# Graph convolution with residual, then a gated mixture of experts

A Trainium2 kernel in raw Bass, and a series of changes to it. Each change is traced through the code, then its result is given.

The kernel counts edges per pair of nodes in windows on TensorE, copies the counts from `ps_w` to SBUF on ScalarE, and moves them by DMA into the matrices `a_t`. TensorE multiplies the rectified hidden features `r_sb` by `a_t`, adding up ten source tiles in the five banks of `ps_g`, which ScalarE copies to `g_sb` and `y_tile` multiplies by `w2_sb`. VectorE adds the degree times `b2_sb` and the `y_tile` result to `x_sb`, takes the statistics with which ScalarE normalises each tile, and later adds the gated expert products. The engines run separate programs, ordered only by semaphores such as `g_done`, `g_out`, `y_done`, `xb_ready` and `x1_ready`. The eight PSUM banks are reused through views, so waits guard banks as well as data.

## The inputs

The reference program's inputs, by name, type and shape:

~~~text
x: float32 [1250, 512]
src: int32 [40000]
dst: int32 [40000]
L0_gnn_W1: float32 [512, 256]
L0_gnn_b1: float32 [256]
L0_gnn_W2: float32 [256, 512]
L0_gnn_b2: float32 [512]
L0_ffn_W_gate: float32 [512, 8]
L0_ffn_b_gate: float32 [8]
L0_ffn_W_thr: float32 [512, 1]
L0_ffn_b_thr: float32 [1]
L0_ffn_W_exp: float32 [8, 512, 512]
L0_ffn_b_exp: float32 [8, 512]
~~~

## The kernel

This version passes the check below. Parts that the changes do not touch are left out, as marked.

~~~python
from contextlib import ExitStack
import concourse.bass as bass
from concourse import mybir
ALU = mybir.AluOpType
ACT = mybir.ActivationFunctionType
AX_X = mybir.AxisListType.X
F32 = mybir.dt.float32
F16 = mybir.dt.float16
I32 = mybir.dt.int32
I16 = mybir.dt.int16
ds = bass.ds
LN_EPS = 1e-5
MAX_THRESHOLD = 0.25
WSCALE = 64.0
def gnn_moe(nc, x, src, dst, W1, b1, W2, b2, Wg, bg, Wt, bt, We, be, out):
    N, D = x.shape
    C = W1.shape[1]
    NE = src.shape[0]
    EXP = We.shape[0]
    TILES = 10
    R = N // TILES
    KD = D // 128
    KC = C // 128
    EP = 125
    GJ = 4
    ROWS = NE // (EP * GJ)
    CH = ROWS * GJ
    WIN = 12
    HI = 10
    LO = 125
    SW = HI * LO
    POS = WIN * HI
    SEG = 126
    SEGS = 2
    HOT = SEGS * SEG
    REC = 2 * SEGS
    SHIFT = 128 - SEG
    NG = 54
    NV = 2 * NG
    CAP = 6
    RINGS = 5
    LAG = 5
    SUM_LAG = 7
    FIXED = ((1, 2, (6, 6)), (2, 1, (4, 4)), (3, 1, (6,)), (4, 1, (5,)), (5, 1, (4,)))
    LOOP = ((1, (5, 5), 0), (2, (4, 4), 0), (3, (6,), 11), (4, (5,), 9), (5, (4,), 7), (10, (6,), 5), (13, (5,), 4),
            (30, (4,), 3), (NG - 1, (3,), 2), (NG, (2,), 0))
    FRONT = max(behind for g, parts, behind in LOOP)
    PADS = max(n * sum(parts) for end, n, parts in FIXED) + 2 * max(sum(parts) + behind for g, parts, behind in LOOP)
    CHUNKS = FRONT + CH + PADS
    WORD = 4096
    ROUND = 12582912.0
    G1 = EXP + 1
    BANK = 512
# ... lines 54 to 57 left out
    with ExitStack() as ctx:
        def sb(name, shape, dt=F32):
            return ctx.enter_context(nc.sbuf_tensor(name, shape, dt))
        def sem(name):
            return ctx.enter_context(nc.semaphore(name))
        ps_g = ctx.enter_context(nc.psum_tensor("ps_g", [128, 5 * BANK], F32))
        ps_w = [ctx.enter_context(nc.psum_tensor(f"ps_w{i}", [128, BANK], F32)) for i in range(2)]
        ps_a = ctx.enter_context(nc.psum_tensor("ps_a", [128, BANK], F32))
        g_view = ps_g[:, 0:KC * SW].rearrange("p (c s) -> p c s", c=KC)
        RING = 4
# ... lines 68 to 71 left out
        YS = len(ps_y)
        ps_first = ps_exp + [ps_w[0][0:R, :], ps_a[0:R, :], ps_w[1][0:R, :]]
        FIRST_AT = (0, 1, 2, 3, 4, 5, 6, 0, 1, 4)
        FILL_AT = TILES - RING
        PAIRS = TILES // 2
        UNITS = PAIRS * (EXP - 1)
        H = D // 2
        ps_y4 = [ps_g[:, 4 * BANK:5 * BANK], ps_g[:, 3 * BANK:4 * BANK], ps_a[:, :], ps_w[1][:, :]]
        ps_x3 = [ps_g[:, 2 * BANK:3 * BANK], ps_g[:, 0:BANK], ps_g[:, BANK:2 * BANK]]
        Y_AFTER = (1, 4, 6, 7)
        X_AFTER = (3, 8, 9)
        ps_spare = ps_w[0]
        BLOCKS = 7
# ... lines 85 to 89 left out
        TABLE = (NV - 4) * POS + SEG
        PIECE = 700
        PIECES = -(-TABLE // PIECE)
        PIECES_AHEAD = 5
# ... lines 94 to 139 left out
        HOTS = 8
# ... lines 141 to 147 left out
        XTS = 4
# ... lines 149 to 162 left out
        KB = 3 * EXP
# ... lines 164 to 170 left out
        W_GROUPS = ((0, 4), (4, 8), (8, TILES))
# ... lines 172 to 174 left out
        S_SLOTS = 3
# ... lines 176 to 217 left out
        ends_ready, wrows_ready, wtab_ready = sem("ends_ready"), sem("wrows_ready"), sem("wtab_ready")
        ln1_mean, ln1_squares, ln1_std, ln1_rstd = sem("ln1_mean"), sem("ln1_squares"), sem("ln1_std"), sem("ln1_rstd")
        w1_mean, w1_ready = sem("w1_mean"), sem("w1_ready")
        r_scaled, b1_ready, b2_done, b2_ready = sem("r_scaled"), sem("b1_ready"), sem("b2_done"), sem("b2_ready")
        x_turned, x_t_ready = sem("x_turned"), sem("x_t_ready")
        r_done, r_ready = sem("r_done"), sem("r_ready")
        hot_ready = [sem(f"hot_ready{p}") for p in range(2)]
        hot_used = sem("hot_used")
        win_done, win_out = sem("win_done"), sem("win_out")
        win_moved = [sem(f"win_moved{q}") for q in range(RINGS)]
        pool_moved = [sem(f"pool_moved{q}") for q in range(RINGS)]
        a_summed = sem("a_summed")
        g_done = sem("g_done")
        we_hi_done, we_lo_done = sem("we_hi_done"), sem("we_lo_done")
        wg_hi_done, wg_lo_done = sem("wg_hi_done"), sem("wg_lo_done")
        deg_done, deg_ready = sem("deg_done"), sem("deg_ready")
        g_out, y_done, xb_ready, x1_ready = sem("g_out"), sem("y_done"), sem("xb_ready"), sem("x1_ready")
        ln2_stats, ln2_mv, ln2_std, ln2_rstd = sem("ln2_stats"), sem("ln2_mv"), sem("ln2_std"), sem("ln2_rstd")
        ln2_shift = sem("ln2_shift")
# ... lines 237 to 243 left out
                                                           sem("s_lo_done"))
        t_added, wb_hi_done, wb_lo_done = sem("t_added"), sem("wb_hi_done"), sem("wb_lo_done")
        product_done = sem("product_done")
        mask_ready, be_hi_done, be_ready, bias_zeroed = sem("mask_ready"), sem("be_hi_done"), sem("be_ready"), sem("bias_zeroed")
        w_hi_done, w_3_ready, w_turned, w_t_ready, bias_done = (sem("w_hi_done"), sem("w_3_ready"), sem("w_turned"),
                                                                sem("w_t_ready"), sem("bias_done"))
        ln1_warm = sem("ln1_warm")
        CONSTS = 9
        SLOTS = TILES
        SLOT_STEPS = 2
        SLOTTED = 13
        RSTD_AT = {1: 0, 4: 1, 8: 2, 12: 3, 16: 4}
        MOMENTS_AHEAD = 4
        POOL_MOVES = 8
        LATE_PIECES = 14
        turn_bank = [ps_g[:, (3 + k) * BANK:(4 + k) * BANK] for k in range(2)]
        r_bank = [ps_g[0:R, (1 + k) * BANK:(1 + k) * BANK + C] for k in range(2)]
        mean_bank = ps_g[:, 2 * BANK:2 * BANK + C]
        G_PARTS = ((0, 1), (1, 5), (5, TILES))
        SUMS_AT = {9: 0, 10: 1, 11: 2}
        tokens = [slice(i * R, (i + 1) * R) for i in range(TILES)]
        def windows_of(g):
            return (2 * g,) if g in (0, 1, NG - 1) else (2 * g, 2 * g + 1)
        def row_of(v):
            return WIN * (v // 2) if v < 4 else WIN * (v - 2)
        def fixed_of(g):
            n, parts = next(((n, parts) for end, n, parts in FIXED if g < end), (0, ()))
            return n, tuple((s, m) for s in range(len(windows_of(g))) for m in parts)
        def loop_of(g):
            parts = next(parts for end, parts, behind in LOOP if g < end)
            return tuple((s, m) for s in range(len(windows_of(g))) for m in parts)
        def size_of(parts):
            return sum(m for s, m in parts if s == 0)
        def stage_of(g):
            return g + sum(n for end, n, parts in FIXED if end <= g)
        def last_step_of(g):
            return g + sum(n for end, n, parts in FIXED if end <= g + 1)
        def hot_at(stage, p):
            return 2 * (stage % 4) + p
        def group_rows(fill, *rows):
            a = 0
            for end, parts, behind in LOOP:
                n, ahead = sum(parts), fixed_of(a)[0] * size_of(fixed_of(a)[1])
                value_of = {"add_a": (n - 1) / 2.0 - CH - ahead, "add_b": (n - 1) / 2.0 - CH - ahead - behind, "first_b": float(behind),
                            "inv": 1.0 / n, "size": float(n * REC * WORD), "base": float((FRONT + CH + ahead) * REC * (WORD + 1))}
                for row, name in rows:
                    fill(row, value_of[name], a, end)
                a = end
        def behind_of(g):
            return next(behind for end, parts, behind in LOOP if g < end)
        def table_part(g):
            return -(-(row_of(windows_of(g)[-1]) * HI + SEG) // PIECE)
        MOVES, MOVED, MOVED_BY, LAST = [], [], {}, {}
        total, total_pool = [0] * RINGS, [0] * RINGS
        MOVED_POOL, MOVED_POOL_BY = [], {}
# ... lines 299 to 316 left out
        def by_pool(g, s):
            return s == 1 and g >= POOL_MOVES
        def move(eng, g, strip, begun):
            q = g % RINGS
            landed = pool_moved[q] if by_pool(g, strip) else win_moved[q]
            for s, a, z, tile, at in MOVES[g]:
                if s == strip:
                    if tile > begun[0]:
                        begun[0] = tile
                        eng.wait_ge(g_done, tile - 2)
                        eng.wait_ge(a_summed, max(tile - 3, 1))
                    eng.dma_start(a_t[tile % 3][at:at + z - a, :].rearrange("p (h l) -> p h l", h=HI),
                                  counts[q][SHIFT + a * HI:SHIFT + z * HI, s * LO:(s + 1) * LO]).then_inc(landed, 16)
        def moved(eng, tile):
            for q in range(RINGS):
                eng.wait_ge(win_moved[q], MOVED_BY[tile][q])
                if MOVED_POOL_BY[tile][q]:
                    eng.wait_ge(pool_moved[q], MOVED_POOL_BY[tile][q])
        PRODUCT, READ = {}, {}
# ... lines 336 to 342 left out
        def expert_of(u):
            return 1 + u // PAIRS
        block = ctx.enter_context(nc.Block())
        @block.sync
        def _(sp):
            sp.dma_start(dst_i[:, :, :], dst.rearrange("(g j e) -> g j e", j=GJ, e=EP)).then_inc(dst_in, 16)
            sp.dma_start(src_i[:, :, :], src.rearrange("(g j e) -> g j e", j=GJ, e=EP)).then_inc(src_in, 16)
            for j in range(TILES // 2):
                if j == 1:
                    sp.dma_start(w1_sb[:, :, :], W1.rearrange("(k p) c -> p k c", p=128)).then_inc(w1_in, 16)
                sp.dma_start(x_sb[0:112, 2 * j:2 * j + 2, :],
                             x[2 * j * R:(2 * j + 2) * R, :].rearrange("(t p) d -> p t d", p=R)[0:112, :, :]).then_inc(x_in[j], 16)
            sp.dma_start(b1_all[:, :], b1.partition_broadcast(R)).then_inc(b1_in, 16)
            sp.dma_start(b1_col[:, :], b1.rearrange("(c p) -> p c", p=128), allow_slow_non_contiguous=True).then_inc(b1_in, 16)
            def load_expert(e):
                sp.dma_start(stage[e % 2][:, :].rearrange("p (k f) -> p k f", k=KD),
                             We[e, :, :].rearrange("(k p) f -> p k f", p=128)).then_inc(we_in[e % 2], 16)
            sp.dma_start(w2_sb[:, :, :], W2.rearrange("(k p) c -> p k c", p=128)).then_inc(w2_in, 16)
            sp.dma_start(b2_sb[:, :], b2.partition_broadcast(R)).then_inc(b2_in, 16)
            sp.dma_start(wg_sb[:, :, 0:EXP], Wg.rearrange("(k p) c -> p k c", p=128)).then_inc(wg_in, 16)
            sp.dma_start(wg_sb[:, :, EXP:G1], Wt.rearrange("(k p) c -> p k c", p=128),
                         allow_slow_non_contiguous=True).then_inc(wg_in, 16)
            sp.dma_start(bg_sb[:, 0:EXP], bg.partition_broadcast(R)).then_inc(bg_in, 16)
            sp.dma_start(bg_sb[:, EXP:G1], bt.partition_broadcast(R)).then_inc(bg_in, 16)
            load_expert(0)
            load_expert(1)
            begun = [2]
            for g in range(NG):
                sp.wait_ge(win_out, g + 1)
                move(sp, g, 0, begun)
                if g < POOL_MOVES:
                    move(sp, g, 1, begun)
            sp.wait_ge(we_lo_done, 1)
            load_expert(2)
            sp.wait_ge(y_done, TILES)
            for r in range(3):
                sp.dma_start(be_in3[r * EXP:(r + 1) * EXP, :], be[:, :]).then_inc(be_in, 16)
            for e in range(3, EXP):
                sp.wait_ge(wb_lo_done, BLOCKS * (e - 2))
                load_expert(e)
            for u in range(UNITS - PAIRS, UNITS):
                for name, i in (("P3", 2 * (u % PAIRS)), ("P4", 2 * (u % PAIRS) + 1)):
                    sp.wait_ge(acc_step, READ[name, u])
                    sp.dma_start(out[i * R:i * R + 112, :], x_sb[0:112, i, :]).then_inc(out_sent, 16)
            sp.wait_ge(out_sent, 32 * TILES)
        @block.gpsimd
        def _(pool):
            nc.gpsimd.memset(ident[:, :], 0.0).then_inc(const_base, 1)
            nc.gpsimd.memset(ones[:, :], 1.0).then_inc(const_ready, 1)
            nc.gpsimd.memset(eps[:, :], LN_EPS).then_inc(const_ready, 1)
            nc.gpsimd.iota(base_row[:, 0:4], pattern=[[WIN, 2], [2 * N, 2]], base=0, channel_multiplier=0,
                           allow_small_or_imprecise_dtypes=True).then_inc(const_ready, 1)
            nc.gpsimd.iota(base_row[:, 4:NV], pattern=[[WIN, NV - 4]], base=2 * WIN, channel_multiplier=0,
                           allow_small_or_imprecise_dtypes=True).then_inc(const_ready, 1)
            nc.gpsimd.iota(last_row[:, 0:4], pattern=[[WIN, 2], [2 * N, 2]], base=WIN - 1, channel_multiplier=0,
                           allow_small_or_imprecise_dtypes=True).then_inc(const_ready, 1)
            nc.gpsimd.iota(last_row[:, 4:NV], pattern=[[WIN, NV - 4]], base=3 * WIN - 1, channel_multiplier=0,
                           allow_small_or_imprecise_dtypes=True).then_inc(const_ready, 1)
            nc.gpsimd.iota(places_all[:, 0:PIECE], pattern=[[1, PIECE]], base=0, channel_multiplier=0,
                           allow_small_or_imprecise_dtypes=True).then_inc(places_ready, 1)
            nc.gpsimd.iota(piece_base[:, :], pattern=[[PIECE, PIECES]], base=0, channel_multiplier=0,
                           allow_small_or_imprecise_dtypes=True).then_inc(places_ready, 1)
# ... lines 405 to 413 left out
            def fill(row, value, a, z):
                nc.gpsimd.memset(row[:, a:z], value).then_inc(rows_ready, 1)
# ... lines 416 to 465 left out
        def _(act):
            def load_rest(k, a, z):
                act.dma_start(x_sb[112:R, a:z, :], x.rearrange("(t p) d -> p t d", p=R)[112:R, a:z, :]).then_inc(x_rest[k], 16)
            act.wait_ge(const_ready, 2)
            nc.scalar.activation(std1[:, 0:1], eps[0:R, :], ACT.Sqrt).then_inc(ln1_warm, 1)
            def moments(i):
                act.wait_ge(x_in[i // 2], 16)
                act.wait_ge(x_rest[min(i // 2, 1)], 16)
                nc.scalar.activation(moment_out[:, :], x_sb[:, i, :], ACT.Copy, scale=-1.0 / D,
                                     accum_out=minus_mean1[:, i:i + 1]).then_inc(ln1_mean, 1)
                act.wait_ge(ln1_mean, i + 1)
                nc.scalar.activation(moment_out[:, :], x_sb[:, i, :], ACT.Square, bias=minus_mean1[:, i:i + 1], scale=1.0,
                                     accum_out=squares1[:, i:i + 1]).then_inc(ln1_squares, 1)
                act.wait_ge(ln1_squares, i + 1)
                nc.scalar.activation(std1[:, i:i + 1], squares1[:, i:i + 1], ACT.Sqrt, bias=eps[0:R, :], scale=1.0 / D).then_inc(ln1_std, 1)
            def turned(i):
                act.wait_ge(x_turned, i + 1)
                if i >= XTS:
                    act.wait_ge(r_done, i - XTS + 1)
                nc.scalar.activation(x_t[i % XTS][:, :, :], turn_bank[i % 2].rearrange("p (k t) -> p k t", k=KD)[:, :, 0:R],
                                     ACT.Copy).then_inc(x_t_ready, 1)
            def rectified(i):
                act.wait_ge(r_done, i + 1)
                act.wait_ge(ln1_rstd, i // 2 + 1)
                nc.scalar.activation(r_sb[:, i, :], r_bank[i % 2], ACT.Copy, scale=rstd1[:, i:i + 1]).then_inc(r_scaled, 1)
            def block_out(g):
                q = g % RINGS
                if g >= RINGS:
                    act.wait_ge(win_moved[q], MOVED[g - RINGS])
                    if MOVED_POOL[g - RINGS]:
                        act.wait_ge(pool_moved[q], MOVED_POOL[g - RINGS])
                act.wait_ge(win_done, g + 1)
                cols = LO * len(windows_of(g))
                nc.scalar.activation(counts[q][:, 0:cols], ps_w[g % 2][:, 0:cols], ACT.Copy).then_inc(win_out, 1)
            def table(k):
                a, z = k * PIECE, min((k + 1) * PIECE, TABLE)
                nc.scalar.activation(places_all[:, a:z], places_all[:, 0:z - a], ACT.Identity, bias=piece_base[:, k:k + 1],
                                     scale=1.0).then_inc(places_ready, 1)
            def bias_sides():
                act.wait_ge(b1_in, 32)
                nc.scalar.activation(b1_all[:, :], b1_all[:, :], ACT.Copy, scale=-1.0).then_inc(b1_ready, 1)
                for c in range(KC):
                    nc.scalar.activation(b1_wide[:, c, :], ones[:, 0:R], ACT.Copy, scale=b1_col[:, c:c + 1]).then_inc(b1_ready, 1)
            load_rest(0, 0, 2)
            load_rest(1, 2, TILES)
# ... lines 511 to 513 left out
            act.wait_ge(self_base, 2)
            act.wait_ge(const_ready, CONSTS)
            for a in (0, WIN):
                at = LO if a == 0 else 2 * LO + WIN
                nc.scalar.activation(self_lo[0:2 * WIN, at:at + WIN], ident[0:2 * WIN, a:a + WIN], ACT.Copy).then_inc(self_ready, 1)
            key_view = keys[:, FRONT * REC:(FRONT + CH) * REC].rearrange("p (c t) -> p c t", t=REC)
            act.wait_ge(keys_turned, 1)
            nc.scalar.activation(key_view[:, :, 0:2], ps_w[0][0:EP, 0:CH].unsqueeze(2).broadcast_to([EP, CH, 2]),
                                 ACT.Copy).then_inc(keys_placed, 1)
            moments(0)
            act.wait_ge(keys_turned, 2)
            nc.scalar.activation(key_view[:, :, 2:REC], ps_w[1][0:EP, 0:CH].unsqueeze(2).broadcast_to([EP, CH, 2]),
                                 ACT.Copy).then_inc(keys_placed, 1)
            turned(0)
            turned(1)
# ... lines 529 to 548 left out
            def high_blocks(e, n):
                w = stage[e % 2][:, :].rearrange("p (k f) -> p k f", k=KD)
                hi = wb_hi[e % 2]
                if n == 0:
# ... lines 553 to 555 left out
                    if e > 2:
                        act.wait_ge(product_done, PRODUCT["P4", PAIRS * (e - 2) - 1])
                    nc.scalar.activation(hi[:, B11, :, :], w[:, 0:2, 0:H], ACT.Copy, scale=WSCALE).then_inc(wb_hi_done, 1)
                if n == 1:
                    nc.scalar.activation(hi[:, B21:B22 + 1, :, :].rearrange("p q k f -> p k q f"),
                                         w[:, 2:4, :].rearrange("p k (q f) -> p k q f", q=2), ACT.Copy, scale=WSCALE).then_inc(wb_hi_done, 1)
                if n == 2 and e > 1:
                    act.wait_ge(t_added, 4 * e)
                    nc.scalar.activation(hi[:, T1:T4 + 1, :, :], t_sum[:, :, :, :], ACT.Copy, scale=WSCALE).then_inc(wb_hi_done, 1)
                if n >= 2 and e == 1:
                    a = T1 + 2 * (n - 2)
# ... lines 567 to 571 left out
            for g in range(first_out, NG):
# ... lines 573 to 575 left out
                    pieces_done += 1
                if g in (38, 40, 42, 44):
                    high_blocks(1, (g - 38) // 2)
                if g == 34:
                    act.wait_ge(we_in[0], 16)
                    nc.scalar.activation(we_hi, stage[0][:, :], ACT.Copy, scale=WSCALE).then_inc(we_hi_done, 1)
                if g == 36:
                    act.wait_ge(wg_in, 32)
                    nc.scalar.activation(wg_2[:, :, 0:G1], wg_sb[:, :, :], ACT.Copy, scale=WSCALE).then_inc(wg_hi_done, 1)
            act.wait_ge(g_done, TILES)
            for a, z in G_PARTS:
                nc.scalar.activation(g_sb[:, :, a * R:z * R], g_view[:, :, a * R:z * R], ACT.Copy).then_inc(g_out, 1)
            def deviation(i):
                act.wait_ge(ln2_mv, i + 1)
                nc.scalar.activation(std2[:, i:i + 1], mv2[:, i, 1:2], ACT.Sqrt, bias=eps[0:R, :], scale=1.0).then_inc(ln2_std, 1)
            def norm(i):
                act.wait_ge(ln2_shift, i + 1)
                if i >= 2:
                    act.wait_ge(xn2_turned, i - 1)
                nc.scalar.activation(xn[i % 2][:, :], x_sb[:, i, :], ACT.Identity, bias=shift2[:, i:i + 1],
                                     scale=rstd2[:, i:i + 1]).then_inc(xn2_ready, 1)
            def turn(i):
                act.wait_ge(xn2_turned, i + 1)
                turned_x = ps_t[i % 2][:, :].rearrange("p (k t) -> p k t", k=KD)[:, :, 0:R]
                nc.scalar.activation(xt[:, :, tokens[i]], turned_x, ACT.Copy).then_inc(xt_ready, 1)
                nc.scalar.activation(xhi[:, :, tokens[i]], turned_x, ACT.Copy).then_inc(xhi_ready, 1)
            def high_sums(j):
                act.wait_ge(s_pads, 1 + S_SLOTS)
                act.wait_ge(s_added, 4 * (j + 1))
                nc.scalar.activation(s_hi[:, j, :, :, :], s_sum[j % S_SLOTS], ACT.Copy).then_inc(s_hi_done, 1)
            for i in range(TILES + 2):
                if i >= 2:
# ... lines 608 to 619 left out
            act.wait_ge(weight_ready, 1)
            nc.scalar.activation(w_hi[:, :, :], weight[:, :, :], ACT.Copy).then_inc(w_hi_done, 1)
            act.wait_ge(w_hi_done, 1)
            nc.scalar.activation(w_3[:, :, 0:2 * EXP].rearrange("p t (r e) -> p t r e", r=2),
                                 w_hi[:, :, :].unsqueeze(2).broadcast_to([R, TILES, 2, EXP]), ACT.Copy).then_inc(w_3_ready, 1)
            for n in range(3):
                high_blocks(2, n)
            act.wait_ge(be_in, 48)
            nc.scalar.activation(be_hi, be_in3, ACT.Copy).then_inc(be_hi_done, 1)
            act.wait_ge(bias_zeroed, 2)
            for g, (a, z) in enumerate(W_GROUPS):
                act.wait_ge(w_turned, g + 1)
                nc.scalar.activation(w_t[0:KB, a * R:z * R], ps_spare[0:KB, 0:(z - a) * R], ACT.Copy).then_inc(w_t_ready, 1)
            for e in range(3, EXP):
                for n in range(3):
# ... lines 635 to 640 left out
        def _(dve):
            def fill(row, value, a, z):
                nc.vector.memset(row[:, a:z], value).then_inc(rows_ready, 1)
            nc.vector.memset(row_add[:, 1, :, 0], 0.0).then_inc(rows_ready, 1)
            group_rows(fill, (row_add[:, 0, :, 0], "add_a"), (row_add[:, 0, :, 1], "add_b"), (row_add[:, 1, :, 1], "first_b"))
            dve.wait_ge(dst_in, 16)
            nc.vector.tensor_reduce(cmin[:, :], dst_i[:, :, :], AX_X, ALU.min).then_inc(prep, 1)
            nc.vector.tensor_reduce(cmax[:, :], dst_i[:, :, :], AX_X, ALU.max).then_inc(prep, 1)
            dve.wait_ge(const_ready, CONSTS)
            dve.wait_ge(prep, 2)
            nc.vector.tensor_tensor(above, last_row[:, :].unsqueeze(1).broadcast_to([ROWS, GJ, NV]),
# ... lines 652 to 680 left out
            dve.wait_ge(wrows_ready, 1)
            dve.wait_ge(rows_ready, 1 + 6 * len(LOOP))
            nc.vector.tensor_tensor(row_ends[:, :, :, :], ps_a[0:1, 0:2 * NV].rearrange("p (a g s) -> p a g s", a=2, s=2),
                                    row_add[:, :, :, :], ALU.add).then_inc(row_step, 1)
# ... lines 685 to 694 left out
            dve.wait_ge(row_step, 6)
            nc.vector.tensor_scalar(row_steps[:, :], row_part[:, :], 1.0, None, ALU.max).then_inc(row_step, 1)
            dve.wait_ge(row_step, 7)
            nc.vector.tensor_copy(wtab[:, NG:2 * NG], row_steps[:, :]).then_inc(wtab_ready, 1)
# ... lines 699 to 704 left out
            def rstd(j):
                dve.wait_ge(ln1_std, 2 * j + 2)
                nc.vector.reciprocal(rstd1[:, 2 * j:2 * j + 2], std1[:, 2 * j:2 * j + 2]).then_inc(ln1_rstd, 1)
            def centre():
                dve.wait_ge(w1_mean, 1)
                nc.vector.scalar_tensor_tensor(out=w1_sb[:, :, :], in0=mean_bank.unsqueeze(1).broadcast_to([128, KD, C]),
                                               scalar=-1.0 / D, in1=w1_sb[:, :, :], op0=ALU.mult, op1=ALU.add).then_inc(w1_ready, 1)
            def first_norm(n):
                if n == 0:
                    centre()
                if n in RSTD_AT:
                    rstd(RSTD_AT[n])
            def places_of(v, n):
                base = places_all[0:EP, 0:SEG]
                return bass.AP(base.tensor, base.offset, [list(base.ap[0]), [0, n], [row_of(v) * HI, SEGS], [2, SEG // 2], [1, 2]])
# ... lines 720 to 737 left out
                def step_done():
                    dve.reg_add(turn_reg, turn_reg, 1)
                    dve.reg_add(need_reg, turn_reg, 1)
# ... lines 741 to 758 left out
            def column_sum(i):
                moved(dve, i)
                if i > 1:
                    dve.wait_ge(a_summed, i - 1)
                nc.vector.tensor_tensor(a_sum, a_t[0] if i == 1 else a_sum, a_t[i % 3], ALU.add).then_inc(a_summed, 1)
            def block_sum(q):
                w = stage[1][:, :].rearrange("p (k f) -> p k f", k=KD)
# ... lines 766 to 777 left out
            def raise_to_bias(half):
                a, z = half * TILES // 2, (half + 1) * TILES // 2
                dve.wait_ge(b1_ready, 1 + KC)
                dve.wait_ge(r_scaled, z)
                nc.vector.tensor_tensor(r_sb[:, a:z, :], r_sb[:, a:z, :], b1_all[:, :].unsqueeze(1).broadcast_to([R, z - a, C]),
                                        ALU.max).then_inc(r_ready, 1)
            RAISE_AT = {11: 0, 17: 1}
            SUM_AT = {5: T1, 6: T3, 7: T2, 8: T4}
            COLUMNS_AT = {LAST[i] + SUM_LAG: i for i in range(1, TILES - 2)}
# ... lines 787 to 802 left out
            def low_block(e, q):
                w = stage[e % 2][:, :].rearrange("p (k f) -> p k f", k=KD)
                of = {B11: w[:, 0:2, 0:H], B21: w[:, 2:4, 0:H], B22: w[:, 2:4, H:D]}
                dve.wait_ge(wb_hi_done, 3 * (e - 1) + (1 if q == B11 else 2 if q <= B22 else 3) + (1 if e > 1 or q >= T1 + 2 else 0))
                nc.vector.scalar_tensor_tensor(out=wb_lo[e % 2][:, q, :, :], in0=of[q] if q <= B22 else t_sum[:, q - T1, :, :],
                                               scalar=WSCALE, in1=wb_hi[e % 2][:, q, :, :],
                                               op0=ALU.mult, op1=ALU.subtract).then_inc(wb_lo_done, 1)
# ... lines 810 to 814 left out
            nc.vector.tensor_reduce(be_mask[:, :], ident[0:KB, EXP:2 * EXP], AX_X, ALU.add).then_inc(mask_ready, 1)
            dve.wait_ge(b2_in, 16)
            dve.wait_ge(b2_done, 1)
            nc.vector.tensor_tensor(b2_sb[:, :], ps_w[1][0:R, :], b2_sb[:, :], ALU.add).then_inc(b2_ready, 1)
            dve.wait_ge(deg_done, 1)
            nc.vector.tensor_copy(deg1[:, :], ps_a[0:R, 0:TILES]).then_inc(deg_ready, 1)
            dve.wait_ge(deg_ready, 1)
            dve.wait_ge(b2_ready, 1)
            dve.wait_ge(bg_in, 32)
            for i in range(TILES):
                nc.vector.scalar_tensor_tensor(out=x_sb[:, i, :], in0=b2_sb[:, :], scalar=deg1[:, i:i + 1], in1=x_sb[:, i, :],
                                               op0=ALU.mult, op1=ALU.add).then_inc(xb_ready, 1)
            def turn_over(i):
                if i < TILES:
                    dve.wait_ge(xb_ready, i + 1)
                    dve.wait_ge(y_done, i + 1)
                    nc.vector.tensor_tensor(x_sb[:, i, :], ps_y[i % YS], x_sb[:, i, :], ALU.add).then_inc(x1_ready, 1)
                if 1 <= i <= TILES:
                    dve.wait_ge(ln2_std, i)
                    nc.vector.reciprocal(rstd2[:, i - 1:i], std2[:, i - 1:i]).then_inc(ln2_rstd, 1)
                if i < TILES:
                    dve.wait_ge(x1_ready, i + 1)
                    nc.vector.bn_stats(stats2[:, i, :], x_sb[:, i, :]).then_inc(ln2_stats, 1)
                if 1 <= i <= TILES:
                    dve.wait_ge(ln2_rstd, i)
                    nc.vector.scalar_tensor_tensor(out=shift2[:, i - 1:i], in0=mv2[:, i - 1, 0:1], scalar=-1.0, in1=rstd2[:, i - 1:i],
                                                   op0=ALU.mult, op1=ALU.mult).then_inc(ln2_shift, 1)
                if i < TILES:
                    dve.wait_ge(ln2_stats, i + 1)
                    nc.vector.bn_aggr(mv2[:, i, :], stats2[:, i, :]).then_inc(ln2_mv, 1)
                if i >= 2:
                    dve.wait_ge(xhi_ready, i - 1)
                    dve.wait_ge(xt_ready, i - 1)
                    nc.vector.tensor_tensor(xlo[:, :, tokens[i - 2]], xt[:, :, tokens[i - 2]],
                                            xhi[:, :, tokens[i - 2]], ALU.subtract).then_inc(xlo_ready, 1)
            def low_sums(j):
                dve.wait_ge(s_hi_done, j + 1)
                nc.vector.tensor_tensor(s_lo[:, j, :, :, :], s_sum[j % S_SLOTS], s_hi[:, j, :, :, :],
                                        ALU.subtract).then_inc(s_lo_done, 1)
            s = [0]
            def step(ins):
                ins.then_inc(gate_step, 1)
                s[0] = s[0] + 1
                dve.wait_ge(gate_step, s[0])
            def per_tile(col):
                return col[:, :].unsqueeze(2).broadcast_to([R, TILES, EXP])
            def gate_weights():
# ... lines 862 to 870 left out
                dve.wait_ge(exps_ready, 2)
                nc.vector.tensor_scalar(te1[:, :], te[:, :], 1.0, None, ALU.add).then_inc(gate_step, 1)
                step(nc.vector.tensor_reduce(ex_sum[:, :], ex[:, :, :], AX_X, ALU.add))
                s[0] = s[0] + 1
# ... lines 875 to 892 left out
            def add_first(i):
                dve.wait_ge(exp_done, i + 1)
                nc.vector.scalar_tensor_tensor(out=x_sb[:, i, :], in0=ps_first[FIRST_AT[i]], scalar=weight_s[:, 0, i:i + 1],
                                               in1=x_sb[:, i, :], op0=ALU.mult, op1=ALU.add).then_inc(acc_step, 1)
            def add_bias(i):
                dve.wait_ge(bias_done, i + 1)
                nc.vector.tensor_tensor(x_sb[:, i, :], ps_spare[0:R, :], x_sb[:, i, :], ALU.add).then_inc(bias_added, 1)
            def add_product(name, u, bank, i, a, z, at):
                dve.wait_ge(product_done, PRODUCT[name, u])
                dve.wait_ge(acc_step, READ[name, u] - 2)
                nc.vector.scalar_tensor_tensor(out=x_sb[:, i, a:z], in0=bank[0:R, at:at + z - a],
                                               scalar=weight_s[:, expert_of(u), i:i + 1], in1=x_sb[:, i, a:z],
                                               op0=ALU.mult, op1=ALU.add).then_inc(acc_step, 1)
# ... lines 906 to 917 left out
            for u in range(UNITS + 1):
# ... lines 919 to 951 left out
                if u == 4:
                    dve.wait_ge(be_hi_done, 1)
                    dve.wait_ge(bias_zeroed, 2)
                    dve.wait_ge(mask_ready, 1)
                    nc.vector.tensor_scalar(be_mask[:, :], be_mask[:, :], -1.0, None, ALU.mult).then_inc(mask_ready, 1)
                    dve.wait_ge(mask_ready, 2)
                    nc.vector.scalar_tensor_tensor(out=be_3[0:KB, :], in0=be_hi, scalar=be_mask[:, :], in1=be_in3,
                                                   op0=ALU.mult, op1=ALU.add).then_inc(be_ready, 1)
        @block.tensor
        def _(pe):
            pe.wait_ge(const_ready, CONSTS)
            pe.wait_ge(hits_ready, 2)
            for a in range(2):
                for j in range(GJ):
                    turned = nc.tensor.transpose(ps_g[0:NV, a * BANK + j * ROWS:a * BANK + (j + 1) * ROWS], hit_idx[:, a, j, :],
                                                 ident[0:ROWS, 0:ROWS])
            turned.then_inc(hits_turned, 1)
            def turn_keys(a, key, bank):
                pe.wait_ge(keys_ready, a + 1)
                for j in range(GJ):
                    turned = nc.tensor.transpose(bank[0:EP, 0:CH].rearrange("p (g j) -> p j g", j=GJ)[:, j, :], key[:, j, :],
                                                 ident[0:ROWS, 0:ROWS])
                turned.then_inc(keys_turned, 1)
# ... lines 975 to 980 left out
            def turn_x(i):
                if i % 2 == 0:
                    pe.wait_ge(x_in[i // 2], 16)
                if i in (0, 2):
                    pe.wait_ge(x_rest[i // 2], 16)
                if i >= 2:
                    pe.wait_ge(x_t_ready, i - 1)
                for k in range(KD):
                    t = nc.tensor.transpose(turn_bank[i % 2][:, k * 128:k * 128 + R], x_sb[:, i, k * 128:(k + 1) * 128], ident[0:R, 0:R])
                t.then_inc(x_turned, 1)
# ... lines 991 to 999 left out
            def hidden(i):
                if i == 0:
                    pe.wait_ge(w1_ready, 1)
                if i >= 2:
                    pe.wait_ge(r_scaled, i - 1)
                pe.wait_ge(x_t_ready, i + 1)
                for k in range(KD):
                    z = nc.tensor.matmul(r_bank[i % 2], x_t[i % XTS][:, k, :], w1_sb[:, k, :], start=(k == 0), stop=(k == KD - 1))
                z.then_inc(r_done, 1)
            cuts = [(c, max(c * SW, k * BANK), min((c + 1) * SW, (k + 1) * BANK))
                    for c in range(KC) for k in range(5) if max(c * SW, k * BANK) < min((c + 1) * SW, (k + 1) * BANK)]
            def aggregate(i, first, last, closes=None):
                if first == 0:
                    moved(pe, i)
                    if i == 0:
                        pe.wait_ge(r_scaled, TILES)
                    pe.wait_ge(r_ready, 1 if i < TILES // 2 else 2)
                for n, (c, a, z) in enumerate(cuts[first:last]):
                    opens = i == 0 and (first + n == 0 or a // BANK != cuts[first + n - 1][1] // BANK)
                    g = nc.tensor.matmul(ps_g[:, a:z], r_sb[:, i, c * 128:(c + 1) * 128], a_t[i % 3][:, a - c * SW:z - c * SW],
                                         start=opens, stop=False, skip_group_check=True)
                    if n == 0 and closes is not None:
                        g.then_inc(win_done, 1)
                if last == len(cuts):
                    g.then_inc(g_done, 1)
            turn_reg = pe.alloc_register("pe_turn")
            pe.reg_mov(turn_reg, 1)
            def slot_behind(step):
                k = step // SLOT_STEPS
                if k * SLOT_STEPS == step and k < SLOTS:
                    if k == 0:
                        turn_x(2)
                        turn_x(3)
                    hidden(k)
                    if k + XTS < TILES:
                        turn_x(k + XTS)
# ... lines 1036 to 1083 left out
            for g in range(NG):
                count(g)
                if g not in pieces:
                    nc.tensor.matmul(ps_w[g % 2][:, 0:2], zeros[0:1, 0:128], zeros[0:1, 0:2], start=False, stop=True,
                                     skip_group_check=True).then_inc(win_done, 1)
                    slot_behind(last_step_of(g))
                else:
                    i, n = pieces[g][0]
                    aggregate(i, n, n + len(pieces[g]), closes=g)
            for g in sorted(pieces):
                if g >= NG:
                    aggregate(TILES - 2, pieces[g][0][1], pieces[g][-1][1] + 1)
            aggregate(TILES - 1, 0, 2)
            pe.wait_ge(w2_in, 16)
            pe.wait_ge(b1_ready, 1 + KC)
            pe.wait_ge(win_out, NG)
            for c in range(KC):
                b = nc.tensor.matmul(ps_w[1][0:R, :], b1_wide[:, c, :], w2_sb[:, c, :], start=(c == 0), stop=(c == KC - 1))
            b.then_inc(b2_done, 1)
            pe.wait_ge(a_summed, TILES - 1)
            for i in range(TILES):
                dg = nc.tensor.matmul(ps_a[0:R, i:i + 1], a_sum[:, i * R:(i + 1) * R], ones[0:R, 0:1], start=True, stop=True)
            dg.then_inc(deg_done, 1)
            aggregate(TILES - 1, 2, len(cuts))
            def y_tile(i):
                pe.wait_ge(g_out, 1 + sum(i >= z for a, z in G_PARTS))
                if i >= YS:
                    pe.wait_ge(x1_ready, i - YS + 1)
                elif i >= 1:
                    pe.wait_ge(g_out, len(G_PARTS))
                for c in range(KC):
                    y = nc.tensor.matmul(ps_y[i % YS], g_sb[:, c, tokens[i]], w2_sb[:, c, :], start=(c == 0), stop=(c == KC - 1))
                y.then_inc(y_done, 1)
            def turn(i):
                pe.wait_ge(xn2_ready, i + 1)
                if i == 1:
                    pe.wait_ge(b2_ready, 1)
                if i > 1:
                    pe.wait_ge(xhi_ready, i - 1)
                if i == 0:
                    pe.wait_ge(deg_ready, 1)
                for k in range(KD):
                    t = nc.tensor.transpose(ps_t[i % 2][:, k * 128:k * 128 + R], xn[i % 2][:, k * 128:(k + 1) * 128], ident[0:R, 0:R])
                t.then_inc(xn2_turned, 1)
            def gate(i):
                pe.wait_ge(xlo_ready, i + 1)
                if i == 0:
                    pe.wait_ge(wg_lo_done, 1)
                    pe.wait_ge(g_out, len(G_PARTS))
                for k in range(KD):
                    nc.tensor.matmul(ps_gate[:, i, :], xhi[:, k, tokens[i]], wg_2[:, k, :], start=(k == 0), stop=False,
                                     skip_group_check=True)
                for k in range(KD):
                    gt = nc.tensor.matmul(ps_gate[:, i, 0:G1], xlo[:, k, tokens[i]], wg_2[:, k, 0:G1], start=False,
                                          stop=(k == KD - 1), skip_group_check=True)
                gt.then_inc(gate_done, 1)
            def first_expert(i):
                bank = ps_first[FIRST_AT[i]]
# ... lines 1142 to 1171 left out
            def tile_of(i, k):
                at = k * N + i * R
                return split[:, at:at + 128], split[:, KD * N + at:KD * N + at + 128]
            def sum_of(j, c, k):
                return s_hi[:, j, c, k, :], s_lo[:, j, c, k, :]
            def product(u, halves, q, out_cols, opens):
                par = expert_of(u) % 2
                for k, (hi_x, lo_x) in enumerate(halves):
                    nc.tensor.matmul(out_cols, hi_x, wb_hi[par][:, q, k, :], start=(opens and k == 0), stop=False, skip_group_check=True)
                    nc.tensor.matmul(out_cols, hi_x, wb_lo[par][:, q, k, :], start=False, stop=False, skip_group_check=True)
                    mm = nc.tensor.matmul(out_cols, lo_x, wb_hi[par][:, q, k, :], start=False, stop=(k == 1), skip_group_check=True)
                mm.then_inc(product_done, 1)
# ... lines 1184 to 1193 left out
            def bias_tile(i):
                if i == 0:
                    pe.wait_ge(w_t_ready, len(W_GROUPS))
                    pe.wait_ge(be_ready, 1)
                else:
                    pe.wait_ge(bias_added, i)
                nc.tensor.matmul(ps_spare[0:R, :], w_t[:, tokens[i]], be_3[:, :], start=True, stop=True).then_inc(bias_done, 1)
            for u in range(UNITS + 1):
                e, j = expert_of(u), u % PAIRS
# ... lines 1203 to 1239 left out
_INS = ['x', 'src', 'dst', 'L0_gnn_W1', 'L0_gnn_b1', 'L0_gnn_W2', 'L0_gnn_b2', 'L0_ffn_W_gate', 'L0_ffn_b_gate',
        'L0_ffn_W_thr', 'L0_ffn_b_thr', 'L0_ffn_W_exp', 'L0_ffn_b_exp']
_OUTS = [((1250, 512), 'float32')]
def kernel(**inputs):
# ... lines 1244 to 1249 left out
    for name in _INS:
        a = _np.ascontiguousarray(inputs[name])
        arrays[f"in_{name}_dram"] = a
        args.append(nc.dram_tensor(f"in_{name}_dram", a.shape, _mybir.dt.from_np(a.dtype), kind="ExternalInput").ap())
    for i, (shape, dtype) in enumerate(_OUTS):
        dt = _mybir.dt.from_np(_np.dtype(dtype))
        args.append(nc.dram_tensor(f"out_{i}_dram", shape, dt, kind="ExternalOutput").ap())
# ... lines 1257 to 1261 left out
~~~

## The check

Each version is built for the chip and then run in the instruction-level simulator with its race detector on. The run must end, and the outputs must be finite and agree with the reference within bounds. A version can fail by a data race (a PSUM bank conflict among them), a semaphore race, a deadlock, NaN or inf, wrong values, a read of memory that it has not written, or a refusal by the build. The simulator fills memory that was never written with NaN and refuses most reads of bytes that still belong to an earlier tile.

## Change 1, to the kernel above

~~~diff
--- before.py
+++ after.py
@@ -224,6 +224,7 @@
         hot_ready = [sem(f"hot_ready{p}") for p in range(2)]
         hot_used = sem("hot_used")
         win_done, win_out = sem("win_done"), sem("win_out")
+        g_begun = sem("g_begun")
         win_moved = [sem(f"win_moved{q}") for q in range(RINGS)]
         pool_moved = [sem(f"pool_moved{q}") for q in range(RINGS)]
         a_summed = sem("a_summed")
@@ -250,6 +251,7 @@
         ln1_warm = sem("ln1_warm")
         CONSTS = 9
         SLOTS = TILES
+        BIAS_AHEAD = 3
         SLOT_STEPS = 2
         SLOTTED = 13
         RSTD_AT = {1: 0, 4: 1, 8: 2, 12: 3, 16: 4}
@@ -582,8 +584,10 @@
                 if g == 36:
                     act.wait_ge(wg_in, 32)
                     nc.scalar.activation(wg_2[:, :, 0:G1], wg_sb[:, :, :], ACT.Copy, scale=WSCALE).then_inc(wg_hi_done, 1)
-            act.wait_ge(g_done, TILES)
+            act.wait_ge(g_begun, 1)
             for a, z in G_PARTS:
+                if a > 0:
+                    act.wait_ge(g_done, TILES)
                 nc.scalar.activation(g_sb[:, :, a * R:z * R], g_view[:, :, a * R:z * R], ACT.Copy).then_inc(g_out, 1)
             def deviation(i):
                 act.wait_ge(ln2_mv, i + 1)
@@ -821,9 +825,11 @@
             dve.wait_ge(deg_ready, 1)
             dve.wait_ge(b2_ready, 1)
             dve.wait_ge(bg_in, 32)
-            for i in range(TILES):
+            def add_bias(i):
                 nc.vector.scalar_tensor_tensor(out=x_sb[:, i, :], in0=b2_sb[:, :], scalar=deg1[:, i:i + 1], in1=x_sb[:, i, :],
                                                op0=ALU.mult, op1=ALU.add).then_inc(xb_ready, 1)
+            for i in range(BIAS_AHEAD):
+                add_bias(i)
             def turn_over(i):
                 if i < TILES:
                     dve.wait_ge(xb_ready, i + 1)
@@ -842,6 +848,8 @@
                 if i < TILES:
                     dve.wait_ge(ln2_stats, i + 1)
                     nc.vector.bn_aggr(mv2[:, i, :], stats2[:, i, :]).then_inc(ln2_mv, 1)
+                if i + BIAS_AHEAD < TILES:
+                    add_bias(i + BIAS_AHEAD)
                 if i >= 2:
                     dve.wait_ge(xhi_ready, i - 1)
                     dve.wait_ge(xt_ready, i - 1)
@@ -1008,17 +1016,20 @@
                 z.then_inc(r_done, 1)
             cuts = [(c, max(c * SW, k * BANK), min((c + 1) * SW, (k + 1) * BANK))
                     for c in range(KC) for k in range(5) if max(c * SW, k * BANK) < min((c + 1) * SW, (k + 1) * BANK)]
+            def cut(i, n):
+                c, a, z = cuts[n]
+                opens = i == 0 and (n == 0 or a // BANK != cuts[n - 1][1] // BANK)
+                return nc.tensor.matmul(ps_g[:, a:z], r_sb[:, i, c * 128:(c + 1) * 128], a_t[i % 3][:, a - c * SW:z - c * SW],
+                                        start=opens, stop=False, skip_group_check=True)
             def aggregate(i, first, last, closes=None):
                 if first == 0:
                     moved(pe, i)
                     if i == 0:
                         pe.wait_ge(r_scaled, TILES)
                     pe.wait_ge(r_ready, 1 if i < TILES // 2 else 2)
-                for n, (c, a, z) in enumerate(cuts[first:last]):
-                    opens = i == 0 and (first + n == 0 or a // BANK != cuts[first + n - 1][1] // BANK)
-                    g = nc.tensor.matmul(ps_g[:, a:z], r_sb[:, i, c * 128:(c + 1) * 128], a_t[i % 3][:, a - c * SW:z - c * SW],
-                                         start=opens, stop=False, skip_group_check=True)
-                    if n == 0 and closes is not None:
+                for n in range(first, last):
+                    g = cut(i, n)
+                    if n == first and closes is not None:
                         g.then_inc(win_done, 1)
                 if last == len(cuts):
                     g.then_inc(g_done, 1)
@@ -1093,7 +1104,11 @@
             for g in sorted(pieces):
                 if g >= NG:
                     aggregate(TILES - 2, pieces[g][0][1], pieces[g][-1][1] + 1)
-            aggregate(TILES - 1, 0, 2)
+            moved(pe, TILES - 1)
+            begin = (0, 3)
+            for n in begin:
+                g = cut(TILES - 1, n)
+            g.then_inc(g_begun, 1)
             pe.wait_ge(w2_in, 16)
             pe.wait_ge(b1_ready, 1 + KC)
             pe.wait_ge(win_out, NG)
@@ -1101,10 +1116,13 @@
                 b = nc.tensor.matmul(ps_w[1][0:R, :], b1_wide[:, c, :], w2_sb[:, c, :], start=(c == 0), stop=(c == KC - 1))
             b.then_inc(b2_done, 1)
             pe.wait_ge(a_summed, TILES - 1)
-            for i in range(TILES):
-                dg = nc.tensor.matmul(ps_a[0:R, i:i + 1], a_sum[:, i * R:(i + 1) * R], ones[0:R, 0:1], start=True, stop=True)
-            dg.then_inc(deg_done, 1)
-            aggregate(TILES - 1, 2, len(cuts))
+            for k, n in enumerate(n for n in range(len(cuts)) if n not in begin):
+                g = cut(TILES - 1, n)
+                for i in range(5 * k, min(5 * k + 5, TILES)):
+                    dg = nc.tensor.matmul(ps_a[0:R, i:i + 1], a_sum[:, i * R:(i + 1) * R], ones[0:R, 0:1], start=True, stop=True)
+                    if i == TILES - 1:
+                        dg.then_inc(deg_done, 1)
+            g.then_inc(g_done, 1)
             def y_tile(i):
                 pe.wait_ge(g_out, 1 + sum(i >= z for a, z in G_PARTS))
                 if i >= YS:
~~~

The change starts `g_sb`'s first copy on `g_begun` after cuts 0 and 3, interleaves the remaining cuts with the degree matmuls, and issues later `xb_ready` updates from `turn_over`. Two things are to be checked: whether the banks of `g_view` read by that copy are free of concurrent matmul writes, and whether each `add_bias` call in `turn_over` runs the function that increments `xb_ready`.

`SW` is 1250 and `BANK` 512, and the five banks of `ps_g` hold `KC` = 2 rows of 1250 columns. So `cuts` starts at columns 0, 512, 1024, 1250, 1536 and 2048, and cuts 2 and 3 both lie in bank 2. TensorE issues cuts 0 and 3, then increments `g_begun`. ScalarE's first copy reads columns 0–124 and 1250–1374, in banks 0 and 2. TensorE goes on to cuts 1, 2, 4 and 5, waiting only on `w2_in`, `b1_ready`, `win_out` and `a_summed`, none of which follows that copy. Cut 2 can write bank 2 while ScalarE reads it. The columns differ, but the Trainium skill's PSUM page makes this a collision that can corrupt the read.

`turn_over` looks `add_bias` up at each call, and the vector program rebinds the name at a later `def add_bias(i)`, which waits for `bias_done` and increments `bias_added`. If the calls of `turn_over`, which are not printed, come after that rebinding, `xb_ready` stops at 3. Either way those calls lie behind `dve.wait_ge(y_done, i + 1)`, and `y_tile(0)` needs that first copy's `g_out`, so the collision is met first.

Verdict: it fails with a data race.

Result: the version failed with a data race.

~~~text
PsumBankConflict: PSUM bank conflict (core 0): Activation READ(ps_g) and the earlier PE WRITE(ps_g) both use PSUM bank 2, partitions 0-31, and nothing orders them: the earlier instruction is PE instruction #720 and engine Activation is only synchronized with PE instructions through #711. Two engines may not access one 2048-byte PSUM bank within the same 32-partition quadrant at the same time, reads included and whether or not their bytes overlap (here partitions 0-127 on PE and 0-127 on Activation): the bank is one single-ported RAM per partition and the hardware does not arbitrate. On trn2 the NEFF runs to completion and NRT reports TRAINIUM_NC_ERROR_TYPE_PSUM_COLLISION (NRT_EXEC_COMPLETED_WITH_ERR, code 1004), a colliding read can return corrupted data and a colliding Activation or DVE write is mostly dropped; measured for every pairing of a PE write, an Activation read or write and a DVE read or write in one block, clean across quadrants and across banks. Order the two with a semaphore wait, or put them on different banks. (neuron-cc's scheduler fences such pairs, in a pass concourse does not run; Tile serializes the accesses to each PSUM bank.)
[cut]
~~~

## Change 2, to the kernel above

~~~diff
--- before.py
+++ after.py
@@ -224,6 +224,7 @@
         hot_ready = [sem(f"hot_ready{p}") for p in range(2)]
         hot_used = sem("hot_used")
         win_done, win_out = sem("win_done"), sem("win_out")
+        g_begun = sem("g_begun")
         win_moved = [sem(f"win_moved{q}") for q in range(RINGS)]
         pool_moved = [sem(f"pool_moved{q}") for q in range(RINGS)]
         a_summed = sem("a_summed")
@@ -250,6 +251,7 @@
         ln1_warm = sem("ln1_warm")
         CONSTS = 9
         SLOTS = TILES
+        BIAS_AHEAD = 3
         SLOT_STEPS = 2
         SLOTTED = 13
         RSTD_AT = {1: 0, 4: 1, 8: 2, 12: 3, 16: 4}
@@ -582,8 +584,11 @@
                 if g == 36:
                     act.wait_ge(wg_in, 32)
                     nc.scalar.activation(wg_2[:, :, 0:G1], wg_sb[:, :, :], ACT.Copy, scale=WSCALE).then_inc(wg_hi_done, 1)
+            act.wait_ge(g_begun, 1)
+            for c in range(KC):
+                nc.scalar.activation(g_sb[:, c, 0:R], g_view[:, c, 0:R], ACT.Copy).then_inc(g_out, 1)
             act.wait_ge(g_done, TILES)
-            for a, z in G_PARTS:
+            for a, z in G_PARTS[1:]:
                 nc.scalar.activation(g_sb[:, :, a * R:z * R], g_view[:, :, a * R:z * R], ACT.Copy).then_inc(g_out, 1)
             def deviation(i):
                 act.wait_ge(ln2_mv, i + 1)
@@ -821,9 +826,11 @@
             dve.wait_ge(deg_ready, 1)
             dve.wait_ge(b2_ready, 1)
             dve.wait_ge(bg_in, 32)
-            for i in range(TILES):
+            def degree_bias(i):
                 nc.vector.scalar_tensor_tensor(out=x_sb[:, i, :], in0=b2_sb[:, :], scalar=deg1[:, i:i + 1], in1=x_sb[:, i, :],
                                                op0=ALU.mult, op1=ALU.add).then_inc(xb_ready, 1)
+            for i in range(BIAS_AHEAD):
+                degree_bias(i)
             def turn_over(i):
                 if i < TILES:
                     dve.wait_ge(xb_ready, i + 1)
@@ -842,6 +849,8 @@
                 if i < TILES:
                     dve.wait_ge(ln2_stats, i + 1)
                     nc.vector.bn_aggr(mv2[:, i, :], stats2[:, i, :]).then_inc(ln2_mv, 1)
+                if i + BIAS_AHEAD < TILES:
+                    degree_bias(i + BIAS_AHEAD)
                 if i >= 2:
                     dve.wait_ge(xhi_ready, i - 1)
                     dve.wait_ge(xt_ready, i - 1)
@@ -1008,17 +1017,20 @@
                 z.then_inc(r_done, 1)
             cuts = [(c, max(c * SW, k * BANK), min((c + 1) * SW, (k + 1) * BANK))
                     for c in range(KC) for k in range(5) if max(c * SW, k * BANK) < min((c + 1) * SW, (k + 1) * BANK)]
+            def cut(i, n):
+                c, a, z = cuts[n]
+                opens = i == 0 and (n == 0 or a // BANK != cuts[n - 1][1] // BANK)
+                return nc.tensor.matmul(ps_g[:, a:z], r_sb[:, i, c * 128:(c + 1) * 128], a_t[i % 3][:, a - c * SW:z - c * SW],
+                                        start=opens, stop=False, skip_group_check=True)
             def aggregate(i, first, last, closes=None):
                 if first == 0:
                     moved(pe, i)
                     if i == 0:
                         pe.wait_ge(r_scaled, TILES)
                     pe.wait_ge(r_ready, 1 if i < TILES // 2 else 2)
-                for n, (c, a, z) in enumerate(cuts[first:last]):
-                    opens = i == 0 and (first + n == 0 or a // BANK != cuts[first + n - 1][1] // BANK)
-                    g = nc.tensor.matmul(ps_g[:, a:z], r_sb[:, i, c * 128:(c + 1) * 128], a_t[i % 3][:, a - c * SW:z - c * SW],
-                                         start=opens, stop=False, skip_group_check=True)
-                    if n == 0 and closes is not None:
+                for n in range(first, last):
+                    g = cut(i, n)
+                    if n == first and closes is not None:
                         g.then_inc(win_done, 1)
                 if last == len(cuts):
                     g.then_inc(g_done, 1)
@@ -1093,7 +1105,11 @@
             for g in sorted(pieces):
                 if g >= NG:
                     aggregate(TILES - 2, pieces[g][0][1], pieces[g][-1][1] + 1)
-            aggregate(TILES - 1, 0, 2)
+            moved(pe, TILES - 1)
+            begin = (0, 2, 3)
+            for n in begin:
+                g = cut(TILES - 1, n)
+            g.then_inc(g_begun, 1)
             pe.wait_ge(w2_in, 16)
             pe.wait_ge(b1_ready, 1 + KC)
             pe.wait_ge(win_out, NG)
@@ -1101,12 +1117,15 @@
                 b = nc.tensor.matmul(ps_w[1][0:R, :], b1_wide[:, c, :], w2_sb[:, c, :], start=(c == 0), stop=(c == KC - 1))
             b.then_inc(b2_done, 1)
             pe.wait_ge(a_summed, TILES - 1)
-            for i in range(TILES):
-                dg = nc.tensor.matmul(ps_a[0:R, i:i + 1], a_sum[:, i * R:(i + 1) * R], ones[0:R, 0:1], start=True, stop=True)
-            dg.then_inc(deg_done, 1)
-            aggregate(TILES - 1, 2, len(cuts))
+            for k, n in enumerate(n for n in range(len(cuts)) if n not in begin):
+                g = cut(TILES - 1, n)
+                for i in range(5 * k, min(5 * k + 5, TILES)):
+                    dg = nc.tensor.matmul(ps_a[0:R, i:i + 1], a_sum[:, i * R:(i + 1) * R], ones[0:R, 0:1], start=True, stop=True)
+                    if i == TILES - 1:
+                        dg.then_inc(deg_done, 1)
+            g.then_inc(g_done, 1)
             def y_tile(i):
-                pe.wait_ge(g_out, 1 + sum(i >= z for a, z in G_PARTS))
+                pe.wait_ge(g_out, KC + sum(i >= z for a, z in G_PARTS))
                 if i >= YS:
                     pe.wait_ge(x1_ready, i - YS + 1)
                 elif i >= 1:
~~~

The change copies `g_sb`'s first tile per `c` after `g_begun`, which follows cuts 0, 2 and 3, and spreads the degree matmuls and `degree_bias` calls. Two things are to be checked: whether the early copies read only `ps_g` banks that the remaining cuts leave alone, and whether each `g_out` count awaited in `y_tile` and `gate` covers all the copies its matmuls depend on.

Five banks of `ps_g` hold `KC` = 2 rows of `SW` = 1250 columns. The early copies read columns 0–124 and 1250–1374, in banks 0 and 2. Cuts 0, 2 and 3, which fill those banks, precede `g_begun`; cuts 1, 4 and 5 write banks 1, 3 and 4. The first place holds.

`g_out` now counts four copies: two for tile 0, then parts `(1, 5)` and `(5, TILES)`. `y_tile(0)` awaits 2. `y_tile(1)` awaits 2 + 1 = 3, and `pe.wait_ge(g_out, len(G_PARTS))` is again 3. That covers its slice, but the line guards its output. `y_tile` does not await the readers of `ps_w[1]` and `ps_a`, and `y_tile(0)` does not await the later copies either, which leaves it `ps_w[0]`; `ps_y[1]` must then lie in `ps_g`. Before the change tile 1's slice needed 2 and the line, which later tiles share, asked for all 3, which points to a bank of one of these tiles that the last part reads.

The last copy reads columns 625–1249 and 1875–2499, banks 1 to 4. At count 3, which `y_tile(2)` awaits too, it can still be reading while `y_tile(2)` writes there with `start=True`. `gate(0)` awaits 3 too, but stands behind `xlo_ready`.

Verdict: it fails with a data race.

Result: the version failed with a data race.

~~~text
PsumBankConflict: PSUM bank conflict (core 0): PE WRITE(ps_g) and the earlier Activation READ(ps_g) both use PSUM bank 1, partitions 0-31, and nothing orders them: the earlier instruction is Activation instruction #142 and engine PE is only synchronized with Activation instructions through #141. Two engines may not access one 2048-byte PSUM bank within the same 32-partition quadrant at the same time, reads included and whether or not their bytes overlap (here partitions 0-127 on Activation and 0-124 on PE): the bank is one single-ported RAM per partition and the hardware does not arbitrate. On trn2 the NEFF runs to completion and NRT reports TRAINIUM_NC_ERROR_TYPE_PSUM_COLLISION (NRT_EXEC_COMPLETED_WITH_ERR, code 1004), a colliding read can return corrupted data and a colliding Activation or DVE write is mostly dropped; measured for every pairing of a PE write, an Activation read or write and a DVE read or write in one block, clean across quadrants and across banks. Order the two with a semaphore wait, or put them on different banks. (neuron-cc's scheduler fences such pairs, in a pass concourse does not run; Tile serializes the accesses to each PSUM bank.)
[cut]
~~~

## Change 3, to the kernel above

This one passes the check and is taken as given; later changes start from it.

~~~diff
--- before.py
+++ after.py
@@ -1008,6 +1008,11 @@
                 z.then_inc(r_done, 1)
             cuts = [(c, max(c * SW, k * BANK), min((c + 1) * SW, (k + 1) * BANK))
                     for c in range(KC) for k in range(5) if max(c * SW, k * BANK) < min((c + 1) * SW, (k + 1) * BANK)]
+            def cut(i, n):
+                c, a, z = cuts[n]
+                opens = i == 0 and (n == 0 or a // BANK != cuts[n - 1][1] // BANK)
+                return nc.tensor.matmul(ps_g[:, a:z], r_sb[:, i, c * 128:(c + 1) * 128], a_t[i % 3][:, a - c * SW:z - c * SW],
+                                        start=opens, stop=False, skip_group_check=True)
             def aggregate(i, first, last, closes=None):
                 if first == 0:
                     moved(pe, i)
~~~

## Change 4, on top of change 3

~~~diff
--- before.py
+++ after.py
@@ -224,6 +224,7 @@
         hot_ready = [sem(f"hot_ready{p}") for p in range(2)]
         hot_used = sem("hot_used")
         win_done, win_out = sem("win_done"), sem("win_out")
+        g_begun = sem("g_begun")
         win_moved = [sem(f"win_moved{q}") for q in range(RINGS)]
         pool_moved = [sem(f"pool_moved{q}") for q in range(RINGS)]
         a_summed = sem("a_summed")
@@ -250,6 +251,7 @@
         ln1_warm = sem("ln1_warm")
         CONSTS = 9
         SLOTS = TILES
+        BIAS_AHEAD = 3
         SLOT_STEPS = 2
         SLOTTED = 13
         RSTD_AT = {1: 0, 4: 1, 8: 2, 12: 3, 16: 4}
@@ -582,8 +584,11 @@
                 if g == 36:
                     act.wait_ge(wg_in, 32)
                     nc.scalar.activation(wg_2[:, :, 0:G1], wg_sb[:, :, :], ACT.Copy, scale=WSCALE).then_inc(wg_hi_done, 1)
+            act.wait_ge(g_begun, 1)
+            for c in range(KC):
+                nc.scalar.activation(g_sb[:, c, 0:R], g_view[:, c, 0:R], ACT.Copy).then_inc(g_out, 1)
             act.wait_ge(g_done, TILES)
-            for a, z in G_PARTS:
+            for a, z in G_PARTS[1:]:
                 nc.scalar.activation(g_sb[:, :, a * R:z * R], g_view[:, :, a * R:z * R], ACT.Copy).then_inc(g_out, 1)
             def deviation(i):
                 act.wait_ge(ln2_mv, i + 1)
@@ -821,9 +826,11 @@
             dve.wait_ge(deg_ready, 1)
             dve.wait_ge(b2_ready, 1)
             dve.wait_ge(bg_in, 32)
-            for i in range(TILES):
+            def degree_bias(i):
                 nc.vector.scalar_tensor_tensor(out=x_sb[:, i, :], in0=b2_sb[:, :], scalar=deg1[:, i:i + 1], in1=x_sb[:, i, :],
                                                op0=ALU.mult, op1=ALU.add).then_inc(xb_ready, 1)
+            for i in range(BIAS_AHEAD):
+                degree_bias(i)
             def turn_over(i):
                 if i < TILES:
                     dve.wait_ge(xb_ready, i + 1)
@@ -842,6 +849,8 @@
                 if i < TILES:
                     dve.wait_ge(ln2_stats, i + 1)
                     nc.vector.bn_aggr(mv2[:, i, :], stats2[:, i, :]).then_inc(ln2_mv, 1)
+                if i + BIAS_AHEAD < TILES:
+                    degree_bias(i + BIAS_AHEAD)
                 if i >= 2:
                     dve.wait_ge(xhi_ready, i - 1)
                     dve.wait_ge(xt_ready, i - 1)
@@ -1019,11 +1028,9 @@
                     if i == 0:
                         pe.wait_ge(r_scaled, TILES)
                     pe.wait_ge(r_ready, 1 if i < TILES // 2 else 2)
-                for n, (c, a, z) in enumerate(cuts[first:last]):
-                    opens = i == 0 and (first + n == 0 or a // BANK != cuts[first + n - 1][1] // BANK)
-                    g = nc.tensor.matmul(ps_g[:, a:z], r_sb[:, i, c * 128:(c + 1) * 128], a_t[i % 3][:, a - c * SW:z - c * SW],
-                                         start=opens, stop=False, skip_group_check=True)
-                    if n == 0 and closes is not None:
+                for n in range(first, last):
+                    g = cut(i, n)
+                    if n == first and closes is not None:
                         g.then_inc(win_done, 1)
                 if last == len(cuts):
                     g.then_inc(g_done, 1)
@@ -1098,7 +1105,11 @@
             for g in sorted(pieces):
                 if g >= NG:
                     aggregate(TILES - 2, pieces[g][0][1], pieces[g][-1][1] + 1)
-            aggregate(TILES - 1, 0, 2)
+            moved(pe, TILES - 1)
+            begin = (0, 2, 3)
+            for n in begin:
+                g = cut(TILES - 1, n)
+            g.then_inc(g_begun, 1)
             pe.wait_ge(w2_in, 16)
             pe.wait_ge(b1_ready, 1 + KC)
             pe.wait_ge(win_out, NG)
@@ -1106,16 +1117,19 @@
                 b = nc.tensor.matmul(ps_w[1][0:R, :], b1_wide[:, c, :], w2_sb[:, c, :], start=(c == 0), stop=(c == KC - 1))
             b.then_inc(b2_done, 1)
             pe.wait_ge(a_summed, TILES - 1)
-            for i in range(TILES):
-                dg = nc.tensor.matmul(ps_a[0:R, i:i + 1], a_sum[:, i * R:(i + 1) * R], ones[0:R, 0:1], start=True, stop=True)
-            dg.then_inc(deg_done, 1)
-            aggregate(TILES - 1, 2, len(cuts))
+            for k, n in enumerate(n for n in range(len(cuts)) if n not in begin):
+                g = cut(TILES - 1, n)
+                for i in range(5 * k, min(5 * k + 5, TILES)):
+                    dg = nc.tensor.matmul(ps_a[0:R, i:i + 1], a_sum[:, i * R:(i + 1) * R], ones[0:R, 0:1], start=True, stop=True)
+                    if i == TILES - 1:
+                        dg.then_inc(deg_done, 1)
+            g.then_inc(g_done, 1)
             def y_tile(i):
                 pe.wait_ge(g_out, 1 + sum(i >= z for a, z in G_PARTS))
                 if i >= YS:
                     pe.wait_ge(x1_ready, i - YS + 1)
                 elif i >= 1:
-                    pe.wait_ge(g_out, len(G_PARTS))
+                    pe.wait_ge(g_out, KC + len(G_PARTS) - 1)
                 for c in range(KC):
                     y = nc.tensor.matmul(ps_y[i % YS], g_sb[:, c, tokens[i]], w2_sb[:, c, :], start=(c == 0), stop=(c == KC - 1))
                 y.then_inc(y_done, 1)
@@ -1134,7 +1148,7 @@
                 pe.wait_ge(xlo_ready, i + 1)
                 if i == 0:
                     pe.wait_ge(wg_lo_done, 1)
-                    pe.wait_ge(g_out, len(G_PARTS))
+                    pe.wait_ge(g_out, KC + len(G_PARTS) - 1)
                 for k in range(KD):
                     nc.tensor.matmul(ps_gate[:, i, :], xhi[:, k, tokens[i]], wg_2[:, k, :], start=(k == 0), stop=False,
                                      skip_group_check=True)
~~~

The change copies `g_sb`'s first tile in `KC` pieces after `g_begun`, reorders the last tile's cuts and degree matmuls, spreads `degree_bias`, and raises two `g_out` waits. Two things are to be checked: whether the `ps_g` banks read after `g_begun` receive no further cuts, and whether the `g_out` count awaited before each `y_tile` covers every `g_sb` slice it reads.

Five banks of `ps_g` hold `KC` = 2 rows of `SW` = 1250 columns, so `cuts` starts at columns 0, 512, 1024, 1250, 1536 and 2048. The copies after `g_begun` read columns 0–124 and 1250–1374, in banks 0 and 2. Of the last tile's cuts, 0, 2 and 3 are all that write those banks, and they come before the increment. Cuts 1, 4 and 5 go to banks 1, 3 and 4, so the first place holds.

ScalarE raises `g_out` to 1 after `g_sb[:, 0, 0:R]` and to 2 after `g_sb[:, 1, 0:R]`; the two remaining parts make it 4. `y_tile(1)` awaits `KC + len(G_PARTS) - 1` = 4, and later tiles follow it on TensorE. `y_tile(0)` awaits `1 + sum(i >= z for a, z in G_PARTS)`, which is 1 + 0, and skips the `elif`.

Its loop over `c` then reads `g_sb[:, 1, tokens[0]]`, whose copy is the second increment. TensorE's waits printed between `g_begun` and `y_tile`, on `w2_in`, `b1_ready`, `win_out` and `a_summed`, do not follow that copy. The read for `c` = 1 is unordered against ScalarE's write.

Verdict: it fails with a data race.

Result: the version failed with a data race.

~~~text
RaceCondition: Single-core race (core 0)
READ(early) without proper synchronization with prior op WRITE(early) which is Activation instruction #140, but this READ is only synchronized with Activation instructions through #139.
Prior Instruction I-873 : ACT Activation out=[dt.float32@early_set+1250:[[2500, 128], [1, 125]]] in=[dt.float32@ps_g_set+1250:[[2560, 128], [1, 125]], 0, 1, 0] func=ActivationFunctionType.Copy  update:S[g_out]++1
Current Instruction I-5933 :  PE Matmult out=[dt.float32@ps_w0_set:[[512, 125], [1, 512]]] in=[dt.float32@w2_sb_set+512:[[1024, 128], [1, 512]], dt.float32@early_set+1250:[[2500, 128], [1, 125]]] start_tensor_calc=False stop_tensor_calc=True tile_size=(128, 128) tile_position=(0, 0)  update:S[y_done]++1
~~~
